# A change to a kernel

A Trainium2 kernel in Tile for eight cores. Each change is traced through the code before it is run; then its result is given, and at the end why.

## The inputs

From the reference program:

~~~python
kernel_name = 'mk_decoder_postln_d1_seqx_r8_5c6ec9'
~~~

The reference program's inputs, by name, type and shape, before any split over the cores:

~~~text
x: bfloat16 [16, 64, 256]
ctx_1024: bfloat16 [16, 64, 128]
L0_attn_Wq: bfloat16 [256, 256]
L0_attn_Wk: bfloat16 [256, 256]
L0_attn_Wv: bfloat16 [256, 256]
L0_attn_Wo: bfloat16 [256, 256]
L0_attn_Wbeta: bfloat16 [256, 16]
L0_attn_ln_w: bfloat16 [16, 16]
L0_attn_ln_b: bfloat16 [16, 16]
L0_attn_Wg1: bfloat16 [256, 16]
L0_attn_Wg2: bfloat16 [16, 256]
L0_attn_norm_w: bfloat16 [256]
L0_xattn_Wq: bfloat16 [256, 2048]
L0_xattn_Wk: bfloat16 [128, 2048]
L0_xattn_Wv: bfloat16 [128, 2048]
L0_xattn_Wo: bfloat16 [2048, 256]
L0_xattn_gq: bfloat16 [128]
L0_xattn_gk: bfloat16 [128]
L0_ffn_w_gate_up: bfloat16 [1408, 256]
L0_ffn_w_down: bfloat16 [256, 704]
~~~

## The kernel

This version passes the check below. Parts that the changes do not touch are left out, as marked.

~~~python
from contextlib import ExitStack, contextmanager
import numpy as np
import ml_dtypes
from concourse import mybir
import concourse.bass as bass
F32 = mybir.dt.float32
BF = mybir.dt.bfloat16
AF = mybir.ActivationFunctionType
OP = mybir.AluOpType
AX = mybir.AxisListType
ENG = mybir.EngineType
MAGIC = 12582912.0
# ... lines 13 to 20 left out
def bc(ap, shape):
    return ap.to_broadcast(shape)
def kernel(tc, ins, outs):
    nc = tc.nc
    V, S, G, T = nc.vector, nc.scalar, nc.gpsimd, nc.tensor
    out = outs[0]
    idx = np.arange(128)
    p16 = idx % 16
    same = (idx[:, None] // 16) == (idx[None, :] // 16)
    trim = np.ones((128, 64), np.float32)
    trim[:, 0:16] = p16[:, None] <= np.arange(16)[None, :]
# ... lines 32 to 40 stand in the diff
        def sb(shape, dt=F32, name=None):
            return W.tile(shape, dt, name=name)
        _n = [0]
# ... lines 44 to 71 stand in the diff
        nc.gpsimd.dma_start(out=wg2[:], in_=ins["L0_attn_Wg2"][:, :])
        ctx_sb = sb([128, 128], BF, "ctx_sb")
        nc.sync.dma_start(out=ctx_sb[:], in_=ins["ctx_1024"][:, :, :].rearrange("b t f -> (b t) f"))
        xwk = sb([128, 2048], BF, "xwk")
        nc.sync.dma_start(out=xwk[:], in_=ins["L0_xattn_Wk"][:, :])
        gq = sb([128, 1], BF, "gq")
        nc.gpsimd.dma_start(out=gq[:], in_=ins["L0_xattn_gq"][:].rearrange("(p o) -> p o", o=1))
        gk = sb([128, 1], BF, "gk")
# ... lines 80 to 97 stand in the diff
            t = sb([128, 1], dt, nm)
            G.memset(t[:], val)
            return t
        eps6 = const(1e-6, "eps6")
        eps5 = const(1e-5, "eps5")
        ones = const(1.0, "ones", BF)
        nmag = const(-MAGIC, "nmag")
        nl128 = const(-float(np.log(128.0)), "nl128")
        ln2 = const(float(np.log(2.0)), "ln2")
        def rsqrt(outap, inap, scale, eps, tmp):
            S.activation(tmp, inap, AF.Ln, bias=eps, scale=scale)
            return S.activation(outap, tmp, AF.Exp, scale=-0.5)
        def sigmoid(outap, inap, clampt, bias=0.0):
# ... lines 111 to 114 left out
        H2 = lambda ap, fh: ap.rearrange("p (c f x) -> p c f x", c=4, f=2)[:, :, fh, :]
# ... lines 116 to 119 left out
        t0b, keb, knb, vb = bd("t0b", range(4)), bd("keb", range(4)), bd("knb", (1, 2, 3)), bd("vb", range(4))
        v4 = [sb([128, 64], BF, f"v{c}") for c in range(4)]
        aq = [sb([128, 4, 4 - c, 16], BF, f"aq{c}") for c in range(4)]
        ch = {c: sb([128, 3, 64], F32, f"ch{c}") for c in (1, 2, 3)}
        akk = {(a, c): sb([128, 4, 128], BF, f"akk{a}{c}") for c in (1, 2, 3) for a in range(c)}
        M = {}
        def proj(p, off, lhs):
            for fh in range(2):
                for k in range(2):
                    T.matmul(H2(p[:, off:off + 256], fh), lhs(k, fh), xT[:, k, :], start=k == 0, stop=k == 1)
        def expand(eng, dst, src):
            return eng.tensor_tensor(out=dst[:].rearrange("p f (g d) -> p f g d", g=8),
                                     in0=bc(src.rearrange("p (f d) -> p f d", f=4).unsqueeze(2), [128, 4, 8, 16]),
                                     in1=bc(bdmask.rearrange("p (g d) -> p g d", g=8).unsqueeze(1), [128, 4, 8, 16]), op=OP.mult)
# ... lines 134 to 143 stand in the diff
                T.matmul(pa[:, 128 * f:128 * f + 128], keb[c1][:, f, :], knb[c][:, f, :], start=True, stop=True)
            return lambda: S.copy(akk[c1, c][:].rearrange("p f x -> p (f x)"), pa[:])
        def mm_kh(c):
            kh = P.tile([128, 64], F32, name=f"kh{c}", tag="kh", bufs=1)
            M["kh", c] = kh
            for f in range(4):
                for c1 in range(c):
                    M["t", c] = T.matmul(kh[:, 16 * f:16 * f + 16], akk[c1, c][:, f, :], v4[c1][:, 16 * f:16 * f + 16], start=c1 == 0, stop=c1 == c - 1)
        def mm_q(c):
            n = 4 - c
            pa = ps()
            pav = pa[:, 0:64 * n].rearrange("p (f x) -> p f x", f=4)
            for f in range(4):
                T.matmul(pav[:, f, :], keb[c][:, f, :], qTn[:].rearrange("p (c f t) -> p c f t", c=4, f=4)[:, c:4, f, :], start=True, stop=True)
            return lambda: V.tensor_tensor(out=aq[c][:].rearrange("p f c t -> p f (c t)"), in0=pav,
# ... lines 159 to 171 stand in the diff
            rR = sb([128, 2, 4], F32, f"rR{c}")
            S.activation(lt[:], s1[:], AF.Ln, bias=eps6[:], scale=1.0 / 16)
            S.activation(rR[:, 1, :], lt[:], AF.Exp, scale=-1.0)
            M["s", c] = S.activation(rR[:, 0, :], lt[:], AF.Exp, scale=-0.5)
            act()
            V.tensor_tensor(out=pb[:, 3, :], in0=pb[:, 0, :], in1=ch[c][:, 0, :], op=OP.mult)
            s3 = sb([128, 3, 4], F32, f"s3{c}")
            V.tensor_reduce(out=s3[:].rearrange("p k f -> p (k f)"), in_=pb[:, 1:4, :].rearrange("p k (f e) -> p (k f) e", f=4),
                            op=OP.add, axis=AX.X)
            V.scalar_tensor_tensor(out=fe(ch[c][:, 2, :]), in0=b16(s3[:, 0, :]), scalar=-1.0 / 16, in1=fe(pb[:, 1, :]), op0=OP.mult, op1=OP.add)
            hide()
            wt = sb([128, 2, 4], F32, f"wt{c}")
# ... lines 184 to 186 left out
            V.tensor_tensor(out=pz[:].rearrange("p k (f e) -> p k f e", f=4), in0=ch[c][:, 1:3, :].rearrange("p k (f e) -> p k f e", f=4),
                            in1=bc(rR[:].unsqueeze(3), [128, 2, 4, 16]), op=OP.mult)
            V.tensor_tensor(out=wz[:], in0=wt[:, 0, :], in1=wt[:, 1, :], op=OP.add)
            V.tensor_tensor(out=pz[:, 0, :], in0=pz[:, 0, :], in1=pz[:, 1, :], op=OP.add)
            V.tensor_tensor(out=wz[:], in0=wz[:], in1=rR[:, 1, :], op=OP.mult)
            V.tensor_tensor(out=fe(pz[:, 1, :]), in0=fe(kh[:]), in1=b16(wz[:]), op=OP.mult)
            M["v", c] = V.tensor_tensor(out=v4[c][:], in0=pz[:, 0, :], in1=pz[:, 1, :], op=OP.subtract)
        og = sb([128, 256], F32, "og")
        sqb = sb([128, 2, 256], BF, "sqb")
        tr = sb([128, 4, 256], F32, "tr")
        ogT = sb([128, 2, 2, 4, 16], BF, "ogT")
# ... lines 198 to 204 stand in the diff
            T.matmul(pr[:, 0:64 * n], bdmask, sqb[:, 0, cs], start=True, stop=True)
            yield
            V.tensor_tensor(out=og[:, cs], in0=pQf, in1=wsig[:, cs], op=OP.mult)
            yield
            rsqrt(tr[:, 1, cs], pr[:, 0:64 * n], 1.0 / 16, eps6[:], tr[:, 0, cs])
            yield
            V.tensor_tensor(out=og[:, cs], in0=og[:, cs], in1=tr[:, 1, cs], op=OP.mult)
            V.tensor_tensor(out=og[:, cs], in0=og[:, cs], in1=qbs[:, cs], op=OP.add)
            yield
            S.activation(sqb[:, 1, cs], og[:, cs], AF.Square)
            pr = ps()
            T.matmul(pr[:, 0:64 * n], bdmask, sqb[:, 1, cs], start=True, stop=True)
            yield
            rsqrt(tr[:, 3, cs], pr[:, 0:64 * n], 1.0 / 16, eps6[:], tr[:, 2, cs])
# ... lines 219 to 224 stand in the diff
        xc = sb([128, 256], F32, "xc")
        xst = sb([128, 6], F32, "xst")
        xmv = sb([128, 2], F32, "xmv")
# ... lines 228 to 238 stand in the diff
            proj(pK, 0, lambda k, fh: wk[:, k, 128 * fh:128 * fh + 128])
# ... lines 240 to 276 stand in the diff
            cenf = sb([128, 2, 16], F32, "cenf")
            cenw = sb([128, 2, 2, 16], BF, "cenw")
            lbd = sb([128, 2, 128], BF, "lbd")
            for fh in range(2):
                G.tensor_scalar(cenf[:, fh, :], cenm, lnf[:, 0, fh:fh + 1], 0.0, OP.mult, OP.add)
# ... lines 282 to 287 stand in the diff
            expand(G, knb[2], C(kTn, 2))
            kTe = sb([128, 256], BF, "kTe")
            V.scalar_tensor_tensor(out=kTe[:], in0=kTn[:], scalar=-1.0, in1=beta[:], op0=OP.mult, op1=OP.mult)
            expand(V, keb[0], C(kTe, 0))
            a01 = mm_a(0, 1)
            a01()
            t0 = sb([128, 256], BF, "t0")
# ... lines 295 to 322 stand in the diff
            mm_kh(2)
# ... lines 324 to 390 stand in the diff
            S.activation(junk[:], y, AF.Square, accum_out=s[:])
            l = sb([128, 1], F32, nm + "l")
            S.activation(l[:], s[:], AF.Ln, bias=eps5[:], scale=1.0 / 256)
# ... lines 394 to 498 stand in the diff
            cc.wait_inc(recv, 16, acquire=[wall[:]])
        wms = sb([128, 6], F32, "wms")
# ... lines 501 to 568 stand in the diff
        axc = sb([128, 1], F32, "axc")
        V.tensor_scalar(axc[:], ax[:], 1.0 / 127.0, 1e-30, OP.mult, OP.max)
        ia = sb([128, 1], F32, "ia")
        V.reciprocal(ia[:], axc[:])
        ix = sb([128, 1], F32, "ix")
        V.scalar_tensor_tensor(out=ix[:], in0=r2[:], scalar=1e8, in1=ia[:], op0=OP.mult, op1=OP.min)
        xr = sb([128, 256], F32, "xr")
        V.tensor_scalar(xr[:], y2[:], ix[:], MAGIC, OP.mult, OP.add)
        sx = sb([128, 1], F32, "sx")
        V.tensor_tensor(out=sx[:], in0=axc[:], in1=r2[:], op=OP.mult)
# ... lines 579 to 604 left out
        V.tensor_tensor(out=ah[:], in0=ah2[:, 0:1], in1=ah2[:, 1:2], op=OP.max)
# ... lines 606 to 610 left out
        V.tensor_tensor(out=ih[:], in0=ih[:], in1=sx[:], op=OP.mult)
# ... lines 612 to 633 left out
        V.scalar_tensor_tensor(out=y3[:], in0=pd[:, 0:256], scalar=sh[:], in1=x2[:], op0=OP.mult, op1=OP.add)
        m3 = sb([128, 1], F32, "m3")
        nm3 = sb([128, 1], F32, "nm3")
        V.tensor_tensor(out=m3[:], in0=pd[:, 256:257], in1=sh[:], op=OP.mult)
# ... lines 638 to 652 left out
~~~

## The check

Each version is built for the chip and then run in the instruction-level simulator with its race detector on. The run must end, and the outputs must be finite and agree with the reference within bounds. A version can fail by a data race, a semaphore race, a deadlock, NaN or inf, wrong values, a read of memory that it has not written, or a refusal by the build. The simulator fills memory that was never written with NaN and refuses most reads of bytes that still belong to an earlier tile. Tile gives a tile its slot at its first write; tiles of one tag take their slots in the order in which the code first writes them, while other ready work may be reordered; a deadlock over slots is found when the kernel is built.

## Change 1, to the kernel above

~~~diff
--- before.py
+++ after.py
@@ -32,9 +32,10 @@
     cen = (p16[:, None] == np.arange(16)[None, :]) - 1.0 / 16
     selg = np.zeros((128, 128), np.float32)
     selg[idx // 16, idx] = 1.0
-    onec = np.zeros((128, 31), np.float32)
-    onec[:, 15] = 1.0
-    table = np.concatenate([np.eye(128), same, trim, cen, selg, onec], axis=1).astype(ml_dtypes.bfloat16)
+    onec = np.zeros((128, 79), np.float32)
+    onec[:, [15, 47]] = 1.0
+    sel2 = (idx[:, None] % 32) == np.arange(16)[None, :]
+    table = np.concatenate([np.eye(128), same, trim, cen, selg, onec, sel2], axis=1).astype(ml_dtypes.bfloat16)
     ctab = nc.inline_tensor(table, name="ctab")
     etab = nc.inline_tensor(np.eye(128).astype(np.float32), name="etab")
     with tc.tile_pool(name="w", bufs=1) as W, tc.tile_pool(name="ps", bufs=1, space=bass.MemoryType.PSUM) as P:
@@ -44,28 +45,32 @@
         def ps(dt=F32, n=512, parts=128, tag="g"):
             _n[0] += 1
             return P.tile([parts, n], dt, name=f"{tag}{_n[0]}", tag=tag, bufs={"g": 4, "x": 2}[tag])
-        S.preload_act_table_set("natural_log_exp_and_others")
         kp = lambda nm: ins[nm][:, :].rearrange("(k p) n -> p k n", p=128)
+        hb = lambda nm: ins[nm][:, :].rearrange("(h g) e -> (g e) h", h=2)
         x_sb = sb([128, 256], BF, "x_sb")
         nc.sync.dma_start(out=x_sb[:], in_=ins["x"][:, :, :].rearrange("b t f -> (b t) f"))
-        ct = sb([128, 495], BF, "ct")
+        ct = sb([128, 559], BF, "ct")
         nc.scalar.dma_start(out=ct[:], in_=ctab[:, :])
         ident, bdmask, trimask, cenm = ct[:, 0:128], ct[:, 128:256], ct[:, 256:320], ct[:, 320:336]
-        selg, onec = ct[0:8, 336:464], ct[:, 464:495]
+        selg, onec, sel2 = ct[0:8, 336:464], ct[:, 464:543], ct[0:64, 543:559]
         wk = sb([128, 2, 256], BF, "wk")
         nc.sync.dma_start(out=wk[:], in_=kp("L0_attn_Wk"))
         wbeta = sb([128, 2, 16], BF, "wbeta")
         nc.scalar.dma_start(out=wbeta[:], in_=kp("L0_attn_Wbeta"))
+        lnt = sb([128, 2, 2], BF, "lnt")
+        nc.gpsimd.dma_start(out=lnt[:, 0, :], in_=hb("L0_attn_ln_w"))
+        nc.gpsimd.dma_start(out=lnt[:, 1, :], in_=hb("L0_attn_ln_b"))
+        lnn = sb([8, 2, 16], BF, "lnn")
+        nc.scalar.dma_start(out=lnn[:], in_=ins["L0_attn_ln_w"][:, :].rearrange("(h g) e -> g h e", h=2))
+        S.preload_act_table_set("natural_log_exp_and_others")
+        w1 = sb([88, 2, 256], BF, "w1")
+        nc.sync.dma_start(out=w1[:], in_=ins["L0_ffn_w_gate_up"][:, :].rearrange("(i p) n -> p i n", p=88))
+        w2 = sb([32, 704], BF, "w2")
+        nc.sync.dma_start(out=w2[:], in_=ins["L0_ffn_w_down"][:, :])
+        wq = sb([128, 2, 256], BF, "wq")
+        nc.sync.dma_start(out=wq[:], in_=kp("L0_attn_Wq"))
         wv = sb([128, 2, 256], BF, "wv")
         nc.sync.dma_start(out=wv[:], in_=kp("L0_attn_Wv"))
-        lnt = sb([128, 2, 2], BF, "lnt")
-        hb = lambda nm: ins[nm][:, :].rearrange("(h g) e -> (g e) h", h=2)
-        nc.scalar.dma_start(out=lnt[:, 0, :], in_=hb("L0_attn_ln_w"))
-        nc.scalar.dma_start(out=lnt[:, 1, :], in_=hb("L0_attn_ln_b"))
-        wq = sb([128, 2, 256], BF, "wq")
-        nc.sync.dma_start(out=wq[:], in_=kp("L0_attn_Wq"))
-        lnn = sb([8, 2, 16], BF, "lnn")
-        nc.gpsimd.dma_start(out=lnn[:], in_=ins["L0_attn_ln_w"][:, :].rearrange("(h g) e -> g h e", h=2))
         wg1 = sb([128, 2, 16], BF, "wg1")
         nc.gpsimd.dma_start(out=wg1[:], in_=kp("L0_attn_Wg1"))
         wg2 = sb([16, 256], BF, "wg2")
@@ -80,18 +85,14 @@
         nc.gpsimd.dma_start(out=gk[:], in_=ins["L0_xattn_gk"][:].rearrange("(p o) -> p o", o=1))
         nw = sb([128, 2], BF, "nw")
         nc.gpsimd.dma_start(out=nw[:], in_=ins["L0_attn_norm_w"][:].rearrange("(j r) -> r j", j=2))
-        w1 = sb([88, 2, 256], BF, "w1")
-        nc.sync.dma_start(out=w1[:], in_=ins["L0_ffn_w_gate_up"][:, :].rearrange("(i p) n -> p i n", p=88))
-        w2 = sb([32, 704], BF, "w2")
-        nc.sync.dma_start(out=w2[:], in_=ins["L0_ffn_w_down"][:, :])
+        woa = sb([128, 2, 256], BF, "woa")
+        nc.sync.dma_start(out=woa[:], in_=kp("L0_attn_Wo"))
         xwv = sb([128, 2048], BF, "xwv")
         nc.sync.dma_start(out=xwv[:], in_=ins["L0_xattn_Wv"][:, :])
-        woa = sb([128, 2, 256], BF, "woa")
-        nc.sync.dma_start(out=woa[:], in_=kp("L0_attn_Wo"))
+        xwq = sb([128, 2, 2048], BF, "xwq")
+        nc.sync.dma_start(out=xwq[:], in_=kp("L0_xattn_Wq"))
         xwo = sb([128, 16, 256], BF, "xwo")
         nc.sync.dma_start(out=xwo[:], in_=ins["L0_xattn_Wo"][:, :].rearrange("(h p) n -> p h n", p=128))
-        xwq = sb([128, 2, 2048], BF, "xwq")
-        nc.sync.dma_start(out=xwq[:], in_=kp("L0_xattn_Wq"))
         eyef = sb([128, 128], F32, "eyef")
         nc.sync.dma_start(out=eyef[:], in_=etab[:, :])
         def const(val, nm, dt=F32):
@@ -134,10 +135,11 @@
         def clamp(outap, inap):
             V.tensor_scalar(outap, inap, -1.0, 40.0, OP.mult, OP.min)
         def mm_c(c):
+            p = P.tile([128, 64], F32, name="pC0", tag="kh", bufs=1) if c == 0 else ps()
             for f in range(4):
-                o = pC[:, 64 * c + 16 * f:64 * c + 16 * f + 16]
                 for n, (l, e) in enumerate(((t0b[c][:, f, :], 0), (t0b[c][:, f, :], 1), (lbd[:, f // 2, :], 0), (lbd[:, f // 2, :], 1))):
-                    T.matmul(o, l, cenw[:, f // 2, e, :], start=n == 0, stop=n == 3)
+                    T.matmul(p[:, 16 * f:16 * f + 16], l, cenw[:, f // 2, e, :], start=n == 0, stop=n == 3)
+            return p
         def mm_a(c1, c):
             pa = ps()
             for f in range(4):
@@ -159,13 +161,17 @@
                                            in1=bc(trimask[:, 0:16 * n].unsqueeze(1), [128, 4, 16 * n]), op=OP.mult)
         def mm_o(c):
             for f in range(4):
-                T.matmul(pQ[:, c:4, 16 * f:16 * f + 16], vb[c][:, f, :], aq[c][:, f, :, :],
-                         start=(c == 0 and f == 0), stop=True, skip_group_check=True)
-        def chain(c, hide, act):
+                fs = slice(16 * f, 16 * f + 16)
+                if c < 3:
+                    T.matmul(pQ[:, c:3, fs], vb[c][:, f, :], aq[c][:, f, 0:3 - c, :], start=(c == 0 and f == 0), stop=True, skip_group_check=True)
+                T.matmul(pQ3[:, 0, fs], vb[c][:, f, :], aq[c][:, f, 3 - c, :], start=(c == 0 and f == 0), stop=True, skip_group_check=True)
+        def chain(c, hide, act, pre=None):
             kh = M["kh", c]
             pb = sb([128, 4, 64], F32, f"pb{c}")
             S.activation(pb[:, 0, :], kh[:], AF.Square)
             V.tensor_tensor(out=pb[:, 1:3, :], in0=bc(kh[:].unsqueeze(1), [128, 2, 64]), in1=ch[c][:, 0:2, :], op=OP.mult)
+            if pre:
+                pre()
             s1 = sb([128, 4], F32, f"s1{c}")
             V.tensor_reduce(out=s1[:], in_=fe(pb[:, 0, :]), op=OP.add, axis=AX.X)
             lt = sb([128, 4], F32, f"lt{c}")
@@ -198,7 +204,7 @@
         def post(lo, hi):
             n = hi - lo
             cs = slice(64 * lo, 64 * hi)
-            pQf = pQ[:, lo:hi, :].rearrange("p c x -> p (c x)")
+            pQf = (pQ if lo == 0 else pQ3)[:, 0:n, :].rearrange("p c x -> p (c x)")
             ov = lambda t: t.rearrange("p (c f t) -> p c f t", c=n, f=4)
             S.activation(sqb[:, 0, cs], pQf, AF.Square)
             pr = ps()
@@ -219,6 +225,43 @@
             yield
             V.tensor_tensor(out=ogT[:, :, :, lo:hi, :].rearrange("p f b c t -> p c (f b) t"), in0=ov(og[:, cs]), in1=ov(tr[:, 3, cs]), op=OP.mult)
             yield
+        cT = sb([128, 128], BF, "cT")
+        gqk = sb([128, 1], F32, "gqk")
+        kTr = sb([128, 16, 128], BF, "kTr")
+        xsq = sb([128, 16, 128], BF, "xsq")
+        kTx = sb([128, 16, 128], BF, "kTx")
+        vN = sb([128, 2, 8, 128], BF, "vN")
+        hs = lambda t, g: t[:, 4 * g:4 * g + 4, :].rearrange("p h x -> p (h x)")
+        def mm_k(g):
+            pk = ps(tag="x")
+            for i in range(4):
+                h = 4 * g + i
+                T.matmul(pk[:, 128 * i:128 * i + 128], xwk[:, 128 * h:128 * h + 128], cT[:], start=True, stop=True)
+            return lambda: S.copy(hs(kTr, g), pk[:])
+        def k_sq(g):
+            V.tensor_tensor(out=hs(xsq, g), in0=hs(kTr, g), in1=hs(kTr, g), op=OP.mult)
+        def mm_ks(g):
+            for h in range(4 * g, 4 * g + 4):
+                T.matmul(pks2[0:64, 0:128], onec[:, 15 - h:79 - h], xsq[:, h, :], start=h == 0, stop=h == 15)
+        def mm_kb(g):
+            pk = ps(tag="x")
+            for i in range(4):
+                T.matmul(pk[:, 128 * i:128 * i + 128], bc(sel2[:, 4 * g + i:4 * g + i + 1], [64, 128]), xrh[:], start=True, stop=True)
+            return lambda: V.scalar_tensor_tensor(out=hs(kTx, g), in0=hs(kTr, g), scalar=gqk[:], in1=pk[:], op0=OP.mult, op1=OP.mult)
+        def mm_v(n):
+            b, q = n // 2, n % 2
+            pv = ps(tag="x")
+            xv = xwv[:].rearrange("p (q h i d) -> p q i h d", q=2, h=4, i=2)
+            for i in range(2):
+                T.matmul(pv[64 * i:64 * i + 64, :], cT[:, 64 * b:64 * b + 64], xv[:, q, i, :, :], start=True, stop=True)
+            return lambda: S.copy(vN[:, b, 4 * q:4 * q + 4, :].rearrange("p h d -> p (h d)"), pv[:])
+        am1, am2 = sb([88, 2], F32, "am1"), sb([32, 1], F32, "am2")
+        sc1, sc2 = sb([88, 2], F32, "sc1"), sb([32, 1], F32, "sc2")
+        iv1, iv2 = sb([88, 2], F32, "iv1"), sb([32, 1], F32, "iv2")
+        qq1, qq2 = sb([88, 2, 256], F32, "qq1"), sb([32, 704], F32, "qq2")
+        w1q, w2q = sb([88, 2, 256], BF, "w1q"), sb([32, 704], BF, "w2q")
+        pay = sb([128, 550], BF, "pay")
+        wall = sb([128, 8, 550], BF, "wall")
         nwf = sb([128, 2], F32, "nwf")
         wop = sb([128, 2, 257], BF, "wop")
         wsum = sb([128, 2], F32, "wsum")
@@ -228,11 +271,10 @@
         with tc.manual_schedule(engines={ENG.PE, ENG.Activation, ENG.DVE, ENG.Pool}):
             xT = sb([128, 2, 128], BF, "xT")
             pt = ps(BF, 1024)
-            for k in range(2):
-                T.transpose(pt[:, 128 * k:128 * k + 128], x_sb[:, 128 * k:128 * k + 128], ident)
-            for k in range(2):
-                V.tensor_copy(xT[:, k, :].rearrange("p (c b t) -> p b c t", c=4, b=2),
-                              pt[:, 128 * k:128 * k + 128].rearrange("p (b c t) -> p b c t", b=2, c=4))
+            pt2 = ps(BF, 1024)
+            for k, (p, cp) in enumerate(((pt, V.tensor_copy), (pt2, S.copy))):
+                T.transpose(p[:, 0:128], x_sb[:, 128 * k:128 * k + 128], ident)
+                cp(xT[:, k, :].rearrange("p (c b t) -> p b c t", c=4, b=2), p[:, 0:128].rearrange("p (b c t) -> p b c t", b=2, c=4))
             wbr = sb([128, 2, 256], BF, "wbr")
             V.tensor_copy(wbr[:].rearrange("p k (h e) -> p (k h) e", e=16), bc(wbeta[:].rearrange("p k h -> p (k h)").unsqueeze(2), [128, 32, 16]))
             pK, pV, pQB = ps(), ps(), ps()
@@ -240,37 +282,41 @@
             proj(pQB, 256, lambda k, fh: wbr[:, k, 128 * fh:128 * fh + 128])
             ksq = sb([128, 256], BF, "ksq")
             S.activation(ksq[:], pK[:, 0:256], AF.Square)
-            V.bn_stats(out=xst[:], in_=x_sb[:])
+            V.tensor_reduce(out=am1[:], in_=w1[:], op=OP.max, axis=AX.X, apply_absolute_value=True)
             beta = sb([128, 256], F32, "beta")
             clamp(beta[:], pQB[:, 256:512])
-            pks = ps()
+            pks = ps(tag="x")
             T.matmul(pks[:, 0:256], bdmask, ksq[:], start=True, stop=True)
-            proj(pV, 0, lambda k, fh: wv[:, k, 128 * fh:128 * fh + 128])
             pw2n = ps(tag="x")
             T.matmul(pw2n[:, 0:32], selg, lnn[:].rearrange("p h e -> p (h e)"), start=True, stop=True)
             proj(pQB, 0, lambda k, fh: wq[:, k, 128 * fh:128 * fh + 128])
+            proj(pV, 0, lambda k, fh: wv[:, k, 128 * fh:128 * fh + 128])
             pg1 = ps(tag="x")
             for k in range(2):
                 T.matmul(pg1[0:16, 0:128], wg1[:, k, :], xT[:, k, :], start=k == 0, stop=k == 1)
+            V.tensor_reduce(out=am2[:], in_=w2[:], op=OP.max, axis=AX.X, apply_absolute_value=True)
             ktl = sb([128, 256], F32, "ktl")
             rk = sb([128, 256], F32, "rk")
+            for c in (1, 2, 3):
+                S.activation(ch[c][:, 0, :].rearrange("p (h b e) -> p h b e", h=2, b=2),
+                             bc(pw2n[:, 0:32].rearrange("p (h e) -> p h e", h=2).unsqueeze(2), [128, 2, 2, 16]), AF.Square)
             S.activation(ktl[:], pks[:, 0:256], AF.Ln, bias=eps6[:])
             S.activation(beta[:], beta[:], AF.Exp)
             S.activation(rk[:], ktl[:], AF.Exp, scale=-0.5)
             S.activation(beta[:], beta[:], AF.Ln, bias=1.0)
-            for c in (1, 2, 3):
-                S.activation(ch[c][:, 0, :].rearrange("p (h b e) -> p h b e", h=2, b=2),
-                             bc(pw2n[:, 0:32].rearrange("p (h e) -> p h e", h=2).unsqueeze(2), [128, 2, 2, 16]), AF.Square)
-            S.activation(beta[:], beta[:], AF.Exp, scale=-1.0, bias=ln2[:])
+            sq = sb([128, 256], F32, "sq")
+            clamp(sq[:], pQB[:, 0:256])
             g1T = sb([16, 128], BF, "g1T")
             S.copy(g1T[:], pg1[0:16, 0:128])
+            S.activation(beta[:], beta[:], AF.Exp, scale=-1.0, bias=ln2[:])
+            S.activation(sq[:], sq[:], AF.Exp)
             pg = ps(tag="x")
             for fh in range(2):
                 T.matmul(H2(pg[:, 0:256], fh), wg2[:, 128 * fh:128 * fh + 128], g1T[:], start=True, stop=True)
-            sq = sb([128, 256], F32, "sq")
-            clamp(sq[:], pQB[:, 0:256])
-            S.activation(sq[:], sq[:], AF.Exp)
+            pc = ps(BF, 1024, tag="x")
+            T.transpose(pc[:, 0:128], ctx_sb[:], ident)
             S.activation(sq[:], sq[:], AF.Ln, bias=1.0)
+            S.copy(cT[:], pc[:, 0:128])
             S.activation(sq[:], sq[:], AF.Exp, scale=-1.0)
             lnf = sb([128, 2, 2], F32, "lnf")
             G.tensor_copy(lnf[:], lnt[:])
@@ -282,6 +328,9 @@
                 G.tensor_scalar(lbd[:, fh, :], bdmask, lnf[:, 1, fh:fh + 1], 0.0, OP.mult, OP.add)
             G.tensor_copy(cenw[:, :, 0, :], cenf[:])
             G.tensor_tensor(out=cenw[:, :, 1, :], in0=cenf[:], in1=cenw[:, :, 0, :], op=OP.subtract)
+            lbB = sb([128, 256], F32, "lbB")
+            for fh in range(2):
+                G.tensor_copy(H2(lbB[:], fh), bc(lnf[:, 1, fh:fh + 1].unsqueeze(2), [128, 4, 32]))
             kTn = sb([128, 256], BF, "kTn")
             V.tensor_tensor(out=kTn[:], in0=pK[:, 0:256], in1=rk[:], op=OP.mult)
             expand(V, knb[1], C(kTn, 1))
@@ -295,28 +344,30 @@
             V.tensor_tensor(out=t0[:], in0=kTn[:], in1=pV[:, 0:256], op=OP.subtract)
             expand(V, t0b[0], C(t0, 0))
             expand(G, t0b[2], C(t0, 2))
-            pC = ps()
             pQ = P.tile([128, 4, 64], F32, name="pQ", tag="q", bufs=1)
-            mm_c(0)
+            pC0 = mm_c(0)
             expand(V, t0b[1], C(t0, 1))
-            mm_c(1)
-            V.tensor_scalar(v4[0][:], pC[:, 0:64], float(1e-6 ** -0.5), None, OP.mult)
+            V.tensor_scalar(v4[0][:], pC0[:, 0:64], float(1e-6 ** -0.5), None, OP.mult)
+            mm_kh(1)
+            pC1 = mm_c(1)
+            S.copy(ch[1][:, 1, :], pC1[:, 0:64])
             expand(V, keb[1], C(kTe, 1))
-            sig = sb([128, 256], F32, "sig")
-            clamp(sig[:], pg[:, 0:256])
             expand(G, keb[2], C(kTe, 2))
             expand(G, knb[3], C(kTn, 3))
-            mm_kh(1)
-            S.copy(ch[1][:, 1, :], pC[:, 64:128])
             a12, a02 = mm_a(1, 2), mm_a(0, 2)
+            k0 = mm_k(0)
+            sig = sb([128, 256], F32, "sig")
             qTn = sb([128, 256], BF, "qTn")
             def act1():
                 a02()
                 a12()
+                pC2 = mm_c(2)
                 S.activation(sig[:], sig[:], AF.Exp)
-                mm_c(2)
-                S.copy(ch[2][:, 1, :], pC[:, 128:192])
-            chain(1, lambda: V.tensor_tensor(out=qTn[:], in0=sq[:], in1=pQB[:, 0:256], op=OP.mult), act1)
+                S.copy(ch[2][:, 1, :], pC2[:, 0:64])
+            def hide1():
+                V.tensor_tensor(out=qTn[:], in0=sq[:], in1=pQB[:, 0:256], op=OP.mult)
+            chain(1, hide1, act1, lambda: clamp(sig[:], pg[:, 0:256]))
+            k0()
             expand(G, vb[0], v4[0][:])
             expand(G, t0b[3], C(t0, 3))
             q0 = mm_q(0)
@@ -324,67 +375,267 @@
             q0()
             q1 = mm_q(1)
             a03, a13, a23 = mm_a(0, 3), mm_a(1, 3), mm_a(2, 3)
+            k1 = mm_k(1)
             def act2():
                 a03()
                 a13()
+                a23()
+                pC3 = mm_c(3)
                 S.activation(sig[:], sig[:], AF.Ln, bias=1.0)
-                a23()
-                mm_c(3)
-                S.copy(ch[3][:, 1, :], pC[:, 192:256])
+                S.copy(ch[3][:, 1, :], pC3[:, 0:64])
                 S.activation(sig[:], sig[:], AF.Exp, scale=-1.0)
             chain(2, q1, act2)
             expand(G, vb[1], v4[1][:])
             expand(G, keb[3], C(kTe, 3))
+            mm_kh(3)
             q2 = mm_q(2)
-            mm_kh(3)
+            pQ3 = ps()[:, 0:64].unsqueeze(1)
             wsig = sb([128, 256], F32, "wsig")
             qbs = sb([128, 256], F32, "qbs")
+            G.tensor_tensor(out=qbs[:], in0=qTn[:], in1=lbB[:], op=OP.add)
             for fh in range(2):
                 G.tensor_scalar(H2(wsig[:], fh), H2(sig[:], fh), lnf[:, 0, fh:fh + 1], 0.0, OP.mult, OP.add)
+            G.tensor_tensor(out=qbs[:], in0=qbs[:], in1=sig[:], op=OP.mult)
+            expand(V, vb[2], v4[2][:])
             q2()
-            expand(V, vb[2], v4[2][:])
+            q3 = mm_q(3)
             mm_o(0)
             mm_o(1)
             mm_o(2)
-            q3 = mm_q(3)
             g0 = post(0, 3)
-            chain(3, lambda: None, lambda: next(g0))
-            for fh in range(2):
-                G.tensor_scalar(H2(qbs[:], fh), H2(qTn[:], fh), lnf[:, 1, fh:fh + 1], 0.0, OP.add, OP.add)
-            G.tensor_tensor(out=qbs[:], in0=qbs[:], in1=sig[:], op=OP.mult)
-            q3()
+            def act3():
+                k1()
+                next(g0)
+            chain(3, q3, act3)
             expand(V, vb[3], v4[3][:])
             mm_o(3)
             next(g0)
-            next(g0)
             g3 = post(3, 4)
             next(g0)
+            k2 = mm_k(2)
+            k2()
+            next(g3)
+            next(g0)
+            V.tensor_scalar(sc1[:], am1[:], 1.0 / 127.0, 1e-8, OP.mult, OP.max)
+            V.tensor_scalar(sc2[:], am2[:], 1.0 / 127.0, 1e-8, OP.mult, OP.max)
+            V.reciprocal(iv1[:], sc1[:])
+            V.reciprocal(iv2[:], sc2[:])
             next(g3)
             next(g0)
             next(g3)
+            k_sq(0)
+            next(g0)
+            next(g3)
+            k3 = mm_k(3)
             next(g3)
             next(g0)
             next(g3)
+            k3()
+            G.tensor_copy(nwf[:], nw[:])
+            for j in range(2):
+                G.tensor_scalar(wop[:, j, 0:256], woa[:, j, :], nwf[:, j:j + 1], 0.0, OP.mult, OP.add)
+            V.tensor_reduce(out=wsum[:], in_=wop[:, :, 0:256], op=OP.add, axis=AX.X)
+            V.tensor_scalar(wop[:, :, 256], wsum[:], 1.0 / 256, None, OP.mult)
             next(g3)
-            next(g0)
-            next(g3)
-            next(g3)
-        with tc.issue_after(M["s", 3].ins), tc.issue_after(M["v", 3].ins):
+            py = ps()
+            for j in range(2):
+                T.matmul(py[:, 0:257], ogT[:, j, :, :, :].rearrange("p b c t -> p (b c t)"), wop[:, j, :], start=j == 0, stop=j == 1)
+            for i in range(2):
+                G.tensor_scalar(qq1[:, i, :], w1[:, i, :], iv1[:, i:i + 1], MAGIC, OP.mult, OP.add)
+                G.tensor_scalar(w1q[:, i, :], qq1[:, i, :], MAGIC, sc1[:, i:i + 1], OP.subtract, OP.mult)
+            G.tensor_scalar(qq2[:], w2[:], iv2[:], MAGIC, OP.mult, OP.add)
+            G.tensor_scalar(w2q[:], qq2[:], MAGIC, sc2[:], OP.subtract, OP.mult)
+            G.memset(pay[64:128, 512:544], 0.0)
+            V.bn_stats(out=xst[:], in_=x_sb[:])
+            k_sq(1)
             V.bn_aggr(out=xmv[:], in_=xst[:])
-            V.tensor_copy(nwf[:], nw[:])
-            for j in range(2):
-                S.activation(wop[:, j, 0:256], woa[:, j, :], AF.Copy, scale=nwf[:, j:j + 1], accum_out=wsum[:, j:j + 1])
             V.tensor_scalar(xc[:], x_sb[:], xmv[:, 0:1], None, OP.subtract)
-            V.tensor_scalar(wop[:, :, 256], wsum[:], 1.0 / 256, None, OP.mult)
-        py = ps()
-        for j in range(2):
-            T.matmul(py[:, 0:257], ogT[:, j, :, :, :].rearrange("p b c t -> p (b c t)"), wop[:, j, :], start=j == 0, stop=j == 1)
-        @contextmanager
-        def after(c, eng="vst"):
-            with ExitStack() as st:
-                for e in eng:
-                    st.enter_context(tc.issue_after(M[e, c].ins))
-                yield
+            y1b = sb([128, 256], BF, "y1b")
+            y1 = sb([128, 256], F32, "y1")
+            mu1 = sb([128, 1], F32, "mu1")
+            V.tensor_copy(mu1[:], py[:, 256:257])
+            k_sq(2)
+            V.scalar_tensor_tensor(out=y1b[:], in0=py[:, 0:256], scalar=mu1[:], in1=xc[:], op0=OP.subtract, op1=OP.add)
+            pks2 = P.tile([64, 128], F32, name="pks2", tag="kh", bufs=1)
+            for g in range(3):
+                mm_ks(g)
+            x1T = sb([128, 2, 128], BF, "x1T")
+            p1 = ps(BF, 1024)
+            for k in range(2):
+                T.transpose(p1[:, 128 * k:128 * k + 128], y1b[:, 128 * k:128 * k + 128], ident)
+            S.copy(x1T[:].rearrange("p k x -> p (k x)"), p1[:, 0:256])
+            k_sq(3)
+            V.scalar_tensor_tensor(out=y1[:], in0=py[:, 0:256], scalar=mu1[:], in1=xc[:], op0=OP.subtract, op1=OP.add)
+            mm_ks(3)
+            xtl = sb([64, 128], F32, "xtl")
+            xrr = sb([64, 128], F32, "xrr")
+            xrh = sb([64, 128], BF, "xrh")
+            rsqrt(xrr[:], pks2[:], 1.0 / 128, eps5[0:64, :], xtl[:])
+            V.tensor_copy(xrh[:], xrr[:])
+            V.tensor_tensor(out=xrh[32:64, :], in0=xrr[32:64, :], in1=xrh[32:64, :], op=OP.subtract)
+            n1j, n1s, l1, r1 = sb([128, 256], BF, "n1j"), sb([128, 1], F32, "n1s"), sb([128, 1], F32, "l1"), sb([128, 1], F32, "r1")
+            R1d, hl1, x1 = sb([128, 1], F32, "R1d"), sb([128, 1], F32, "hl1"), sb([128, 256], F32, "x1")
+            G.tensor_tensor(out=gqk[:], in0=gq[:], in1=gk[:], op=OP.mult)
+            G.tensor_scalar(gqk[:], gqk[:], float(1.0 / np.sqrt(128.0)), 0.0, OP.mult, OP.add)
+            qTx = sb([128, 16, 128], BF, "qTx")
+            sqT = sb([128, 16, 128], BF, "sqT")
+            pss = P.tile([128, 16], F32, name="pss", tag="q", bufs=1)
+            tq = sb([128, 16], F32, "tq")
+            rq = sb([128, 16], F32, "rq")
+            def mm_xq(g):
+                pq = ps()
+                for i in range(4):
+                    h = 4 * g + i
+                    for k in range(2):
+                        T.matmul(pq[:, 128 * i:128 * i + 128], xwq[:, k, 128 * h:128 * h + 128], x1T[:, k, :], start=k == 0, stop=k == 1)
+                S.copy(hs(qTx, g), pq[:])
+            def q_sq(g):
+                V.tensor_tensor(out=hs(sqT, g), in0=hs(qTx, g), in1=hs(qTx, g), op=OP.mult)
+                for h in range(4 * g, 4 * g + 4):
+                    T.matmul(pss[:, h:h + 1], sqT[:, h, :], ones[:], start=True, stop=True)
+            prob = sb([128, 16, 64], BF, "prob")
+            pT = sb([128, 8, 128], BF, "pT")
+            oT = sb([128, 16, 128], BF, "oT")
+            sm = sb([128, 16, 64], F32, "sm")
+            ex = sb([128, 16, 64], F32, "ex")
+            mx = sb([128, 16], F32, "mx")
+            nb = sb([128, 16], F32, "nb")
+            den = sb([128, 16], F32, "den")
+            rden = sb([128, 16], F32, "rden")
+            H4 = lambda t, g: t[:, 4 * g:4 * g + 4]
+            psx = {}
+            def mm_s(g):
+                psx[g] = ps()
+                for i in range(4):
+                    h = 4 * g + i
+                    for b in range(2):
+                        T.matmul(psx[g][64 * b:64 * b + 64, 64 * i:64 * i + 64], qTx[:, h, 64 * b:64 * b + 64], kTx[:, h, 64 * b:64 * b + 64], start=True, stop=True)
+            sv = lambda g: psx[g][:, 0:256].rearrange("p (h x) -> p h x", h=4)
+            def s_max(g):
+                V.tensor_reduce(out=H4(mx, g), in_=sv(g), op=OP.max, axis=AX.X)
+            def s_sub(g):
+                V.tensor_tensor(out=H4(sm, g), in0=sv(g), in1=bc(H4(mx, g).unsqueeze(2), [128, 4, 64]), op=OP.subtract)
+            def s_mul(g, eng):
+                eng.tensor_tensor(out=H4(sm, g), in0=H4(sm, g), in1=bc(H4(rq, g).unsqueeze(2), [128, 4, 64]), op=OP.mult)
+                S.activation(H4(ex, g), H4(sm, g), AF.Exp)
+            def s_den(g):
+                V.tensor_reduce(out=H4(den, g), in_=H4(ex, g), op=OP.add, axis=AX.X)
+            def s_prob(g, eng):
+                V.reciprocal(H4(rden, g), H4(den, g))
+                eng.tensor_tensor(out=H4(prob, g), in0=H4(ex, g), in1=bc(H4(rden, g).unsqueeze(2), [128, 4, 64]), op=OP.mult)
+            def s_fused(h):
+                S.activation(ex[:, h, :], psx[h // 4][:, 64 * (h % 4):64 * (h % 4) + 64], AF.Exp, scale=rq[:, h:h + 1], bias=nb[:, h:h + 1], accum_out=den[:, h:h + 1])
+            def mm_p(g):
+                pp = ps(BF, 1024, tag="x")
+                for i in range(2):
+                    T.transpose(pp[:, 128 * i:128 * i + 128], prob[:, 4 * g + 2 * i:4 * g + 2 * i + 2, :].rearrange("p h x -> p (h x)"), ident)
+                S.copy(pT[:, 2 * g:2 * g + 2, :].rearrange("p h x -> p (h x)"), pp[:, 0:256])
+            def mm_ov(g):
+                po2 = [ps(tag="x"), ps(tag="x")]
+                for i in range(4):
+                    h = 4 * g + i
+                    hp, par = h // 2, 64 * (h % 2)
+                    for b in range(2):
+                        T.matmul(po2[i // 2][:, 128 * (i % 2) + 64 * b:128 * (i % 2) + 64 * b + 64], vN[par:par + 64, b, hp, :],
+                                 pT[par:par + 64, hp, 64 * b:64 * b + 64], start=True, stop=True)
+                V.tensor_copy(oT[:, 4 * g:4 * g + 2, :].rearrange("p h x -> p (h x)"), po2[0][:, 0:256])
+                S.copy(oT[:, 4 * g + 2:4 * g + 4, :].rearrange("p h x -> p (h x)"), po2[1][:, 0:256])
+            def mm_w(g):
+                for h in range(4 * g, 4 * g + 4):
+                    T.matmul(pO[:, 0:256], oT[:, h, :], xwo[:, h, :], start=h == 0, stop=h == 15, skip_group_check=True)
+                    T.matmul(pO[:, 256:257], oT[:, h, :], womb[:, h:h + 1], start=False, stop=h == 15, skip_group_check=True)
+            kb0, kb1 = mm_kb(0), mm_kb(1)
+            kb0()
+            kb1()
+            mm_xq(0)
+            kb2 = mm_kb(2)
+            q_sq(0)
+            kb2()
+            mm_xq(1)
+            kb3 = mm_kb(3)
+            q_sq(1)
+            kb3()
+            S.activation(n1j[:], y1[:], AF.Square, accum_out=n1s[:])
+            mm_s(0)
+            mm_xq(2)
+            S.activation(l1[:], n1s[:], AF.Ln, bias=eps5[:], scale=1.0 / 256)
+            S.activation(r1[:], l1[:], AF.Exp, scale=-0.5)
+            S.activation(R1d[:], l1[:], AF.Exp, scale=-1.0, bias=nl128[:])
+            S.activation(hl1[:], l1[:], AF.Copy, scale=-0.5)
+            G.tensor_scalar(x1[:], y1[:], r1[:], 0.0, OP.mult, OP.add)
+            womb = sb([128, 16], BF, "womb")
+            wf = sb([128, 16, 128], F32, "wf")
+            G.tensor_tensor(out=wf[:], in0=xwo[:, :, 0:128], in1=xwo[:, :, 128:256], op=OP.add)
+            for n in (64, 32, 16, 8, 4, 2, 1):
+                G.tensor_tensor(out=wf[:, :, 0:n], in0=wf[:, :, 0:n], in1=wf[:, :, n:2 * n], op=OP.add)
+            G.tensor_scalar(womb[:], wf[:, :, 0], 1.0 / 256, 0.0, OP.mult, OP.add)
+            s_max(0)
+            q_sq(2)
+            mm_xq(3)
+            vv0, vv1 = mm_v(0), mm_v(1)
+            mm_s(1)
+            s_max(1)
+            q_sq(3)
+            mm_s(2)
+            mm_s(3)
+            S.activation(tq[:], pss[:], AF.Ln, bias=eps5[:], scale=R1d[:])
+            S.activation(rq[:], tq[:], AF.Exp, scale=-0.5, bias=hl1[:])
+            s_sub(0)
+            s_sub(1)
+            vv0()
+            vv1()
+            s_mul(0, V)
+            s_mul(1, V)
+            s_max(2)
+            s_max(3)
+            V.scalar_tensor_tensor(out=nb[:, 8:16], in0=mx[:, 8:16], scalar=-1.0, in1=rq[:, 8:16], op0=OP.mult, op1=OP.mult)
+            vv2, vv3 = mm_v(2), mm_v(3)
+            for h in (8, 9):
+                s_fused(h)
+            vv2()
+            vv3()
+            for h in (10, 11):
+                s_fused(h)
+            pw = ps(BF, 1024)
+            for k in range(2):
+                for i in range(2):
+                    T.transpose(pw[:, 176 * k + 88 * i:176 * k + 88 * i + 88], w1q[:, i, 128 * k:128 * k + 128], ident[0:88, 0:88])
+            pw2 = ps(BF, 1024)
+            for i in range(6):
+                n = 128 if i < 5 else 64
+                T.transpose(pw2[0:n, 32 * i:32 * i + 32], w2q[:, 128 * i:128 * i + n], ident[0:32, 0:32])
+            V.tensor_copy(pay[:, 0:352], pw[:, 0:352])
+            V.tensor_copy(pay[:, 352:512], pw2[:, 0:160])
+            V.tensor_copy(pay[0:64, 512:544], pw2[0:64, 160:192])
+            with nc.allow_low_precision(reason="column means of the quantised weights"):
+                V.tensor_reduce(out=pay[:, 544:550], in_=pay[:, 352:544].rearrange("p (i o) -> p i o", i=6), op=OP.add, axis=AX.X)
+            s_den(0)
+            s_prob(0, V)
+            mm_p(0)
+            s_den(1)
+            s_prob(1, V)
+            mm_p(1)
+            s_prob(2, V)
+            for h in (12, 13):
+                s_fused(h)
+            mm_ov(0)
+            for h in (14, 15):
+                s_fused(h)
+            pO = P.tile([128, 512], F32, name="pO", tag="q", bufs=1)
+            mm_p(2)
+            mm_ov(1)
+            s_prob(3, V)
+            mm_w(0)
+            mm_p(3)
+            mm_ov(2)
+            mm_w(1)
+            mm_ov(3)
+            mm_w(2)
+            mm_w(3)
+            y2 = sb([128, 256], F32, "y2")
+            mu2 = sb([128, 1], F32, "mu2")
+            V.tensor_copy(mu2[:], pO[:, 256:257])
+            V.scalar_tensor_tensor(out=y2[:], in0=pO[:, 0:256], scalar=mu2[:], in1=x1[:], op0=OP.subtract, op1=OP.add)
         def sumsq_ln(y, nm):
             junk = sb([128, 256], BF, nm + "j")
             s = sb([128, 1], F32, nm + "s")
@@ -394,105 +645,6 @@
             rr = sb([128, 1], F32, nm + "r")
             S.activation(rr[:], l[:], AF.Exp, scale=-0.5)
             return l, rr
-        y1b = sb([128, 256], BF, "y1b")
-        y1 = sb([128, 256], F32, "y1")
-        mu1 = sb([128, 1], F32, "mu1")
-        V.tensor_copy(mu1[:], py[:, 256:257])
-        V.scalar_tensor_tensor(out=y1b[:], in0=py[:, 0:256], scalar=mu1[:], in1=xc[:], op0=OP.subtract, op1=OP.add)
-        V.scalar_tensor_tensor(out=y1[:], in0=py[:, 0:256], scalar=mu1[:], in1=xc[:], op0=OP.subtract, op1=OP.add)
-        l1, r1 = sumsq_ln(y1[:], "n1")
-        R1d = sb([128, 1], F32, "R1d")
-        hl1 = sb([128, 1], F32, "hl1")
-        S.activation(R1d[:], l1[:], AF.Exp, scale=-1.0, bias=nl128[:])
-        S.activation(hl1[:], l1[:], AF.Copy, scale=-0.5)
-        x1 = sb([128, 256], F32, "x1")
-        G.tensor_scalar(x1[:], y1[:], r1[:], 0.0, OP.mult, OP.add)
-        with after(3):
-            cT = sb([128, 128], BF, "cT")
-            pc = ps(BF, 1024, tag="x")
-            T.transpose(pc[:, 0:128], ctx_sb[:], ident)
-            V.tensor_copy(cT[:], pc[:, 0:128])
-            gqk = sb([128, 1], F32, "gqk")
-            kTr = sb([128, 16, 128], BF, "kTr")
-            xsq = sb([128, 16, 128], BF, "xsq")
-            kTx = sb([128, 16, 128], BF, "kTx")
-            vT = sb([128, 16, 128], BF, "vT")
-            vwo = sb([128, 2, 8, 257], BF, "vwo")
-            hs = lambda t, g: t[:, 4 * g:4 * g + 4, :].rearrange("p h x -> p (h x)")
-            for g in range(4):
-                pk = ps(tag="x")
-                for i in range(4):
-                    h = 4 * g + i
-                    T.matmul(pk[:, 128 * i:128 * i + 128], xwk[:, 128 * h:128 * h + 128], cT[:], start=True, stop=True)
-                S.copy(hs(kTr, g), pk[:])
-                G.tensor_tensor(out=hs(xsq, g), in0=hs(kTr, g), in1=hs(kTr, g), op=OP.mult)
-        with after(3):
-            for g in range(4):
-                pv = ps(tag="x")
-                for i in range(4):
-                    h = 4 * g + i
-                    T.matmul(pv[:, 128 * i:128 * i + 128], xwv[:, 128 * h:128 * h + 128], cT[:], start=True, stop=True)
-                S.copy(hs(vT, g), pv[:])
-            pks2 = ps(tag="x")
-            for h in range(16):
-                T.matmul(pks2[0:16, 0:128], onec[:, 15 - h:31 - h], xsq[:, h, :], start=h == 0, stop=h == 15)
-            xtl = sb([16, 128], F32, "xtl")
-            xrr = sb([16, 128], F32, "xrr")
-            rsqrt(xrr[:], pks2[0:16, 0:128], 1.0 / 128, eps5[0:16, :], xtl[:])
-            xrh = sb([16, 2, 128], BF, "xrh")
-            V.tensor_copy(xrh[:, 0, :], xrr[:])
-            V.tensor_tensor(out=xrh[:, 1, :], in0=xrr[:], in1=xrh[:, 0, :], op=OP.subtract)
-        G.tensor_tensor(out=gqk[:], in0=gq[:], in1=gk[:], op=OP.mult)
-        G.tensor_scalar(gqk[:], gqk[:], float(1.0 / np.sqrt(128.0)), 0.0, OP.mult, OP.add)
-        for g in range(4):
-            with after(3):
-                pk = ps(tag="x")
-                for i in range(4):
-                    for e in range(2):
-                        T.matmul(pk[:, 128 * i:128 * i + 128], bc(ident[0:16, 4 * g + i:4 * g + i + 1], [16, 128]), xrh[:, e, :], start=e == 0, stop=e == 1)
-                V.scalar_tensor_tensor(out=hs(kTx, g), in0=hs(kTr, g), scalar=gqk[:], in1=pk[:], op0=OP.mult, op1=OP.mult)
-        vsum = sb([128, 2, 8], F32, "vsum")
-        for hp in range(8):
-            with after(3):
-                pv = ps(tag="x")
-                for b in range(2):
-                    for i in range(2):
-                        T.matmul(pv[64 * i:64 * i + 64, 256 * b:256 * b + 256], vT[:, 2 * hp + i, 64 * b:64 * b + 64], xwo[:, 2 * hp + i, :], start=True, stop=True)
-                for b in range(2):
-                    S.activation(vwo[:, b, hp, 0:256], pv[:, 256 * b:256 * b + 256], AF.Copy, accum_out=vsum[:, b, hp:hp + 1])
-        V.tensor_scalar(vwo[:, :, :, 256], vsum[:], 1.0 / 256, None, OP.mult)
-        def qdq(wt, parts, tiles, n, nm):
-            am = sb([parts, tiles], F32, nm + "am")
-            V.tensor_reduce(out=am[:], in_=wt, op=OP.max, axis=AX.X, apply_absolute_value=True)
-            sc = sb([parts, tiles], F32, nm + "sc")
-            V.tensor_scalar(sc[:], am[:], 1.0 / 127.0, 1e-8, OP.mult, OP.max)
-            iv = sb([parts, tiles], F32, nm + "iv")
-            V.reciprocal(iv[:], sc[:])
-            qq = sb([parts, tiles, n], F32, nm + "qq")
-            o = sb([parts, tiles, n], BF, nm + "o")
-            for i in range(tiles):
-                G.tensor_scalar(qq[:, i, :], wt[:, i, :], iv[:, i:i + 1], MAGIC, OP.mult, OP.add)
-                V.tensor_scalar(o[:, i, :], qq[:, i, :], MAGIC, sc[:, i:i + 1], OP.subtract, OP.mult)
-            return o
-        with after(3):
-            w1q = qdq(w1[:], 88, 2, 256, "w1")
-            w2q = qdq(w2[:].unsqueeze(1), 32, 1, 704, "w2")
-            pay = sb([128, 550], BF, "pay")
-            G.memset(pay[64:128, 512:544], 0.0)
-            pw = ps(BF, 1024, tag="x")
-            for k in range(2):
-                for i in range(2):
-                    T.transpose(pw[:, 176 * k + 88 * i:176 * k + 88 * i + 88], w1q[:, i, 128 * k:128 * k + 128], ident[0:88, 0:88])
-            V.tensor_copy(pay[:, 0:352], pw[:, 0:352])
-            pw2 = ps(BF, 1024, tag="x")
-            for i in range(6):
-                n = 128 if i < 5 else 64
-                T.transpose(pw2[0:n, 32 * i:32 * i + 32], w2q[:, 0, 128 * i:128 * i + n], ident[0:32, 0:32])
-            V.tensor_copy(pay[:, 352:512], pw2[:, 0:160])
-            V.tensor_copy(pay[0:64, 512:544], pw2[0:64, 160:192])
-            with nc.allow_low_precision(reason="column means of the quantised weights"):
-                V.tensor_reduce(out=pay[:, 544:550], in_=pay[:, 352:544].rearrange("p (i o) -> p i o", i=6), op=OP.add, axis=AX.X)
-        wall = sb([128, 8, 550], BF, "wall")
         with tc.collective(replica_groups=[list(range(8))], shared_outs=[wall[:]], sems=1) as cc:
             (recv,) = cc.sems
             cc.remote_dma_broadcast_einops(wall[:], pay[:], remote_sem=recv, repeat="R p f -> S p R f")
@@ -501,68 +653,6 @@
         V.tensor_reduce(out=wms[:], in_=wall[:, :, 544:550].rearrange("p r i -> p i r"), op=OP.add, axis=AX.X)
         wmb = sb([128, 6], BF, "wmb")
         V.tensor_scalar(wmb[:], wms[:], 1.0 / 256, None, OP.mult)
-        x1T = sb([128, 2, 128], BF, "x1T")
-        p1 = ps(BF, 1024)
-        for k in range(2):
-            T.transpose(p1[:, 128 * k:128 * k + 128], y1b[:, 128 * k:128 * k + 128], ident)
-        V.tensor_copy(x1T[:].rearrange("p k x -> p (k x)"), p1[:, 0:256])
-        qTx = sb([128, 16, 128], BF, "qTx")
-        sqT = sb([128, 16, 128], BF, "sqT")
-        pss = P.tile([128, 16], F32, name="pss", tag="kh", bufs=1)
-        for g in range(4):
-            pq = ps()
-            for i in range(4):
-                h = 4 * g + i
-                for k in range(2):
-                    T.matmul(pq[:, 128 * i:128 * i + 128], xwq[:, k, 128 * h:128 * h + 128], x1T[:, k, :], start=k == 0, stop=k == 1)
-            qg = qTx[:, 4 * g:4 * g + 4, :].rearrange("p h x -> p (h x)")
-            V.tensor_copy(qg, pq[:])
-            S.activation(sqT[:, 4 * g:4 * g + 4, :].rearrange("p h x -> p (h x)"), qg, AF.Square)
-            for i in range(4):
-                h = 4 * g + i
-                T.matmul(pss[:, h:h + 1], sqT[:, h, :], ones[:], start=True, stop=True)
-        tq = sb([128, 16], F32, "tq")
-        rq = sb([128, 16], F32, "rq")
-        S.activation(tq[:], pss[:], AF.Ln, bias=eps5[:], scale=R1d[:])
-        S.activation(rq[:], tq[:], AF.Exp, scale=-0.5, bias=hl1[:])
-        prob = sb([128, 16, 64], BF, "prob")
-        pT = sb([128, 8, 128], BF, "pT")
-        pO = P.tile([128, 512], F32, name="pO", tag="q", bufs=1)
-        sm = sb([128, 16, 64], F32, "sm")
-        ex = sb([128, 16, 64], F32, "ex")
-        mx = sb([128, 16], F32, "mx")
-        den = sb([128, 16], F32, "den")
-        rden = sb([128, 16], F32, "rden")
-        for g in range(4):
-            psx = ps()
-            hg = slice(4 * g, 4 * g + 4)
-            for i in range(4):
-                h = 4 * g + i
-                for b in range(2):
-                    T.matmul(psx[64 * b:64 * b + 64, 64 * i:64 * i + 64], qTx[:, h, 64 * b:64 * b + 64], kTx[:, h, 64 * b:64 * b + 64], start=True, stop=True)
-            sv = psx[:, 0:256].rearrange("p (h x) -> p h x", h=4)
-            V.tensor_reduce(out=mx[:, hg], in_=sv, op=OP.max, axis=AX.X)
-            V.tensor_tensor(out=sm[:, hg, :], in0=sv, in1=bc(mx[:, hg].unsqueeze(2), [128, 4, 64]), op=OP.subtract)
-        for g in range(4):
-            hg = slice(4 * g, 4 * g + 4)
-            (G if g in (1, 3) else V).tensor_tensor(out=sm[:, hg, :], in0=sm[:, hg, :], in1=bc(rq[:, hg].unsqueeze(2), [128, 4, 64]), op=OP.mult)
-            S.activation(ex[:, hg, :], sm[:, hg, :], AF.Exp)
-            V.tensor_reduce(out=den[:, hg], in_=ex[:, hg, :], op=OP.add, axis=AX.X)
-            V.reciprocal(rden[:, hg], den[:, hg])
-            (G if g in (0,) else V).tensor_tensor(out=prob[:, hg, :], in0=ex[:, hg, :], in1=bc(rden[:, hg].unsqueeze(2), [128, 4, 64]), op=OP.mult)
-            pp = ps(BF, 1024)
-            for i in range(2):
-                T.transpose(pp[:, 128 * i:128 * i + 128], prob[:, 4 * g + 2 * i:4 * g + 2 * i + 2, :].rearrange("p h x -> p (h x)"), ident)
-            S.copy(pT[:, 2 * g:2 * g + 2, :].rearrange("p h x -> p (h x)"), pp[:, 0:256])
-            for i in range(2):
-                hp = 2 * g + i
-                for b in range(2):
-                    T.matmul(pO[64 * b:64 * b + 64, 0:257], pT[:, hp, 64 * b:64 * b + 64], vwo[:, b, hp, :],
-                             start=hp == 0, stop=hp == 7, skip_group_check=True)
-        y2 = sb([128, 256], F32, "y2")
-        mu2 = sb([128, 1], F32, "mu2")
-        V.tensor_copy(mu2[:], pO[:, 256:257])
-        V.scalar_tensor_tensor(out=y2[:], in0=pO[:, 0:256], scalar=mu2[:], in1=x1[:], op0=OP.subtract, op1=OP.add)
         l2, r2 = sumsq_ln(y2[:], "n2")
         ax = sb([128, 1], F32, "ax")
         V.tensor_reduce(out=ax[:], in_=y2[:], op=OP.max, axis=AX.X, apply_absolute_value=True)
~~~

### Trace

1. Hunks in order.
- Table: `onec` grows to 79 columns and `sel2` is added.
- Loads: `ct` becomes 559 columns; DMAs are reordered; the table preload moves.
- `mm_c`: `pC0` goes on tag "kh", the others on "g".
- `mm_o`/`chain`/`post`: the c=3 output moves to `pQ3` on "g"; `pre` is added.
- New helpers `mm_k`, `k_sq`, `mm_ks`, `mm_kb`, `mm_v`; new tile `vN`; the tiles `cT`, `pay`, `wall` move up.
- Prologue: `pt2`, `am1`, `am2`, `pc`, `lbB`.
- Scan: reordered q, a and kh products.
- The cross attention moves into the manual schedule. `vwo` is replaced by `vN`, `oT`, `womb`, `mm_ov` and `mm_w`. The `after` blocks and `qdq` are removed.

2. Do the table columns match? 128+128+64+16+128+79+16 = 559, and the slices 464:543 and 543:559 agree. In `onec[:, 15 - h:79 - h]` the width is 64. The ones at 15 and 47 land at h and 32+h: rows 0 and 32 for h=0, 7 and 39 for h=7, 15 and 47 for h=15. Rows 16 to 31 and 48 to 63 sum to zero, and `eps5[0:64, :]` keeps the logarithm finite there. `sel2` holds ones at p=j and p=32+j, so `mm_kb` returns the bf16 value plus its residual. `xrh[32:64, :]` is first written by the full `tensor_copy`, and both SBUF inputs of the subtract start at partition 32. This part holds.

3. Can "g" (four slots) block in the first half? First writes run pt, pt2, pK, pQB, then pV, whose slot comes from pt after its copy. `kTn` frees pK and `t0` frees pV. At `a12, a02` the live tiles are pQB and those two, leaving room for pC1 and pC2. At chain 2, q0 has been read, so q1, a03, a13 and a23 fill all four. `pC3 = mm_c(3)` then needs one back, and `a03()` precedes it in `act2` on ScalarE with no dependence on later PE work. At chain 3, q3, pQ3 and the first `pr` make three. No cycle forms.

4. Tag "x" (two slots) in the same part: pks and pw2n are followed by pg1, which gets a slot once the Squares or `ktl` have read theirs. pg and pc follow. `pc` is copied before k0's tile, and pg is read by the `pre` clamp in chain 1, before `k1`. `k1()` runs in `act3`, ahead of `k2`. "kh": pC0 is read by the `v4[0]` line before `mm_kh(1)`; kh3 ends in chain 3, before `pks2`. "q": pQ ends at the second `next(g0)`, then pss, then pO after `tq`.

5. Do the generators advance enough? `post` has seven yields, counting the yield that opens the hunk's context before `ogT`. g0 gets one in `act3` and six afterwards; g3 gets seven, the last before `py`. `ogT` is complete for all four chunks.

6. Is the pQ split right? For c=0, `aq[0][:, f, 0:3, :]` goes to pQ columns 0:3 and index 3 goes to pQ3. For c=2 the slices are 0:1 and index 1; for c=3 only `aq[3][:, f, 0, :]` is used. `start` occurs once per bank, at c=0, f=0, so later columns find clear bits and overwrite, then accumulate. The same scheme serves pO: column 256 at h=0 has `start=False` after the start on 0:256. This is the disjoint-column idiom of the Trainium skill's PSUM page.

7. Second half of the slots. `psx[0]` to `psx[3]` occupy all four "g" slots after `mm_s(3)`. `s_sub(0)` and `s_sub(1)` release two before `pw` and `pw2`. `s_fused` reads only psx 2 and 3. "x": vv0 and vv1 are copied before vv2 and vv3 are written, and those before `mm_p(0)`. Each `mm_ov` copies both tiles before the next pair. No cycle here either.

8. Values of the new attention. `mm_v` writes head 8q+2h+i to partition half i and pair 4q+h, which matches `hp, par = h // 2, 64 * (h % 2)`. The two halves of pv are different quadrants, so their starts do not disturb each other. `nb` is -mx*rq, so the fused exponential equals the subtract and multiply form. `womb` folds 256 columns to 128 and then to one, and divides by 256. `lbB` broadcasts the bias that the earlier add applied per half. No wrong index appears.

9. Which new matmuls contract fewer than 128 partitions? `mm_kb` uses 64 at row 0 and the weight transposes start at row 0. `mm_ov` is different: `vN[par:par + 64, b, hp, :]` against `pT[par:par + 64, hp, ...]`. The row tile is therefore 0 for an even head and 64 for an odd head. Which bank does each write? The output is `po2[i // 2][:, 128 * (i % 2) + 64 * b:...]`.
For g=0:
- i=0: par=0, po2[0], columns 0:64 and 64:128.
- i=1: par=64, po2[0], columns 128:192 and 192:256.
- i=2: par=0, po2[1].
- i=3: par=64, po2[1].

Each output spans all 128 partitions. Row tiles 0 and 64 therefore write the same bank in all four quadrants, with no instruction between them.

10. Does anything order i=0, b=1 against i=1, b=0? Both are on TensorE, the columns are disjoint, and neither reads what the other writes. The Trainium skill's PSUM page says different row tiles may not access one bank at the same time, software must keep them apart, and such writes raise the collision at four or more fp32 columns; here there are 64. The TensorE page has matmuls in distinct row groups starting about 4 ns apart, so they overlap. Tile's bank tracking leaves two TensorE instructions with queue order only, which does not cover row tiles. A separate PSUM tile per row tile would be the safe form, but `i // 2` pairs one even with one odd head in each tile. The same holds for g=1, 2 and 3.

11. Did the earlier code have this? Its `vwo` matmuls used `pT[:, hp, ...]` over all 128 partitions, so one row tile covered the array. The hazard comes with this change.

12. Remaining operands. GpSimd touches only SBUF in the added lines: `wop`, `qq1`, `wf`, `lbB`. `pay[64:128, 512:544]` is zeroed and `pay[0:64, 512:544]` copied before the reduction, which stays inside `allow_low_precision`. `pks2`, `womb` and `xrh` are bound before the helpers that use them are called.

13. Weighing. No build refusal, slot cycle, unwritten read or wrong index was found. The one fault is the pair of row tiles sharing a PSUM bank in `mm_ov`, met first in `mm_ov(0)`. The forecast is a PSUM bank conflict reported as a race. The doubt is whether the check models overlap between row tiles.

Verdict before the run: it fails with a data race (chance of passing: 25 in 100).

### Result

The version failed with a data race.

~~~text
concourse.bass_interp.WorkerRaceCondition: Worker process crashed during simulation: 1 (exit code 1), 2 (exit code 1), 3 (exit code 1), 4 (exit code 1), 5 (exit code 1), 6 (exit code 1), 7 (exit code 1), 8 (exit code 1)
Worker 1 raised bass_rust.PsumBankConflict: PSUM bank conflict (core 0): PE WRITE(x55_933) and the earlier PE WRITE(x55_933) both use PSUM bank 5, partitions 0-31, and nothing orders them: the earlier instruction is PE instruction #682 and engine PE is only synchronized with PE instructions through #674. PSUM collision: two Tensor Engine matmuls from different row tiles (stationary operands at SBUF partitions 0 and 64, tiling mode 64x128) write the same PSUM bank quadrant (partitions 0-127 and 0-127) without ordering. The PE array runs different row tiles of one tiling mode concurrently; on tr [cut]
Prior Instruction I-936 :  PE Matmult out=[dt.float32@x55_933_set+64:[[512, 128], [1, 64]]] in=[dt.bfloat16@pT_721_set+64:[[1024, 64], [1, 64]], dt.bfloat16@vN_199_set+1024:[[2048, 64], [1, 128]]] start_tensor_calc=True stop_tensor_calc=True tile_size=(64, 128) tile_position=(0, 0) ldweights=False  layer=timed_kernel
Current Instruction I-937 :  PE Matmult out=[dt.float32@x55_933_set+128:[[512, 128], [1, 64]]] in=[dt.bfloat16@pT_721_set+65536:[[1024, 64], [1, 64]], dt.bfloat16@vN_199_set+131072:[[2048, 64], [1, 128]]] start_tensor_calc=True stop_tensor_calc=True tile_size=(64, 128) tile_position=(64, 0) ldweights=False  layer=timed_kernel
Prior Instruction Traceback:
File "kernel.py", line 621, in kernel
mm_ov(0)
File "kernel.py", line 539, in mm_ov
T.matmul(po2[i // 2][:, 128 * (i % 2) + 64 * b:128 * (i % 2) + 64 * b + 64], vN[par:par + 64, b, hp, :],
~~~

## Trying a fix

Steps 9 and 10 found this fault. I-936 is i=0, b=1 (row tile 0) and I-937 is i=1, b=0 (row tile 64); `po2[i // 2]` puts both in x55_933, bank 5. Each `po2` tile has to hold one parity only, with copies that restore head order.

~~~diff
--- before.py
+++ after.py
@@ -537,8 +537,9 @@
                     hp, par = h // 2, 64 * (h % 2)
                     for b in range(2):
-                        T.matmul(po2[i // 2][:, 128 * (i % 2) + 64 * b:128 * (i % 2) + 64 * b + 64], vN[par:par + 64, b, hp, :],
+                        T.matmul(po2[i % 2][:, 128 * (i // 2) + 64 * b:128 * (i // 2) + 64 * b + 64], vN[par:par + 64, b, hp, :],
                                  pT[par:par + 64, hp, 64 * b:64 * b + 64], start=True, stop=True)
-                V.tensor_copy(oT[:, 4 * g:4 * g + 2, :].rearrange("p h x -> p (h x)"), po2[0][:, 0:256])
-                S.copy(oT[:, 4 * g + 2:4 * g + 4, :].rearrange("p h x -> p (h x)"), po2[1][:, 0:256])
+                og4 = oT[:, 4 * g:4 * g + 4, :].rearrange("p (j s) x -> p s j x", s=2)
+                V.tensor_copy(og4[:, 0, :, :], po2[0][:, 0:256].rearrange("p (j x) -> p j x", j=2))
+                S.copy(og4[:, 1, :, :], po2[1][:, 0:256].rearrange("p (j x) -> p j x", j=2))
             def mm_w(g):
                 for h in range(4 * g, 4 * g + 4):
~~~

With `po2[i % 2]`, heads i=0 and 2 use row tile 0 in one bank, and heads 1 and 3 use row tile 64 in the other. First writes keep their order and tag "x" still needs two slots; a slot is reused only after its copy. The strided copies put columns 0:128 at heads 4g and 4g+1, and 128:256 at 4g+2 and 4g+3. The remaining risk is a fault behind this one, in `mm_w` or the collective; none was found. Chance of passing: 87 in 100.

The patched version passed the check.

The run confirms that one parity per `po2` tile clears the conflict and that the strided copies keep the values right; the patched version was not run on a chip. The patch cures the fault, and all four calls of `mm_ov` are mended by it. The `V.tensor_copy` of `po2[0]` now waits for the matmuls of i=2, where before those of i=1 were enough.

## Why change 1 failed

Different row tiles of one tiling mode may not write one PSUM bank quadrant at the same time, and queue order on TensorE does not keep them apart, even at disjoint columns. The rule stands on the Trainium skill's PSUM page. Before the change the `vwo` matmuls contracted all 128 partitions, so each used all rows of the array and no two could run in different row tiles.

The fault is real on a chip: the page measured error 1004 at four or more fp32 columns, and here there are 64. This kernel on a chip was not run.

The trace in hindsight. Steps 9 to 11 decided it, and they rested on printed lines. Step 9 lists the writes by head, bank and row tile, step 10 names the pair that the message reports, and step 11 shows that the change brought the hazard in.

Recounted: 559 table columns, seven yields with seven advances of each generator, and 64 columns per write. The result settles the doubt in step 13: the check does model row tiles that overlap. The patched version leaves the slots, the pQ split and the tables unchanged and passes, which agrees with steps 2 to 8 for the simulator.

To carry over. When a change splits a matmul's contraction into operands that fall in different row tiles, here those that start at partitions 0 and 64, list the row tile and PSUM bank of each write, and check that no bank quadrant receives two row tiles of one tiling mode without a wait or an explicit drain between them, even at disjoint columns.
